# Reordering the tail of the first layer's pipeline over row tiles: the cross-partition carry matmul, the running sums of the last tiles, and the epilogue on the tensor, scalar and vector engines

A Trainium2 kernel in raw Bass, reviewed for correctness before it was run.

## The reference

~~~python
import numpy as np
import jax
import jax.numpy as jnp
def _softmax(x, axis=-1):
    return jax.nn.softmax(x, axis=axis)
def _gelu(x):
    return jax.nn.gelu(x, approximate=True)
def _silu(x):
    return jax.nn.silu(x)
def _sigmoid(x):
    return jax.nn.sigmoid(x)
def _layernorm(x, axis=-1, eps=1e-05):
    m = jnp.mean(x, axis=axis, keepdims=True)
    v = jnp.var(x, axis=axis, keepdims=True)
    return (x - m) / jnp.sqrt(v + eps)
def _scatter_add(tgt, idx, src, axis=0):
    return tgt.at[idx].add(src)
def _segment_sum(src, seg, n):
    return jax.ops.segment_sum(src, seg, n)
kernel_name = 'mk_gnn_resnorm_d2_gnn_r64_d3580a'
def setup_inputs(seed: int=0):
    np.random.seed(seed)
    _w = jnp.asarray
    def _rec_inputs():
        import jax
        import jax.numpy as jnp
        _gk = jax.random.key(seed)
        x = -0.000202 + 1 * jax.random.normal(jax.random.fold_in(_gk, 1), (50000, 128), jnp.float32)
        src = jax.random.randint(jax.random.fold_in(_gk, 2), (25000,), 0, 50000, jnp.int32)
        dst = jax.random.randint(jax.random.fold_in(_gk, 3), (25000,), 0, 50000, jnp.int32)
        _o = jnp.argsort(dst, stable=True)
        src = src[_o]
        dst = dst[_o]
        edge_attr3_4x1 = jax.random.uniform(jax.random.fold_in(_gk, 12), (25000, 4, 1), jnp.float32, 0.0, 1)
        edge_attr_70 = 0.000111316 + 1.00009 * jax.random.normal(jax.random.fold_in(_gk, 13), (25000, 70), jnp.float32)
        return (x, src, dst, edge_attr3_4x1, edge_attr_70)
    x, src, dst, edge_attr3_4x1, edge_attr_70 = _rec_inputs()
    def _L0_gnn_setup():
        import jax, jax.numpy as jnp
        import numpy as np
        N_NODES = 50000
        IN_C = 128
        OUT_C = 128
        EDGE_F = 65
        N_EDGES = 12500
        EDGE_ATTR_COLS = 70
        key = jax.random.key(seed)
        ks = jax.random.split(key, 10)
        fcat = 3 * IN_C + EDGE_F
        sc = lambda d: 1.0 / np.sqrt(d)
        return {'x': jax.random.normal(ks[0], (N_NODES, IN_C), dtype=jnp.float32), 'edge_index': jax.random.randint(ks[1], (2, N_EDGES), 0, N_NODES, dtype=jnp.int32), 'edge_attr': jax.random.normal(ks[2], (N_EDGES, EDGE_ATTR_COLS), dtype=jnp.float32), 'Wf': jax.random.normal(ks[3], (fcat, IN_C), dtype=jnp.float32) * sc(fcat), 'bf': jnp.zeros((IN_C,), dtype=jnp.float32), 'Wq': jax.random.normal(ks[4], (IN_C, IN_C), dtype=jnp.float32) * sc(IN_C), 'Wk': jax.random.normal(ks[5], (IN_C, IN_C), dtype=jnp.float32) * sc(IN_C), 'Wa': jax.random.normal(ks[6], (IN_C, 1), dtype=jnp.float32) * sc(IN_C), 'Wu': jax.random.normal(ks[7], (IN_C, OUT_C), dtype=jnp.float32) * sc(IN_C), 'bu': jnp.zeros((OUT_C,), dtype=jnp.float32)}
    _L0_gnn_all = _L0_gnn_setup()
    _L0_gnn_in = {k: v for k, v in _L0_gnn_all.items() if k in ('Wf', 'bf', 'Wq', 'Wk', 'Wa', 'Wu', 'bu')}
    del _L0_gnn_all
    def _L1_gnn_setup():
        import jax, jax.numpy as jnp
        import numpy as np
        N_NODES = 50000
        N_EDGES = 12500
        N_HEADS = 4
        FEAT = 128
        key = jax.random.key(seed)
        k1, k2, k3, k4 = jax.random.split(key, 4)
        h = jax.random.normal(k1, (N_NODES, FEAT), dtype=jnp.float32)
        e = jax.random.uniform(k2, (N_EDGES, N_HEADS, 1), dtype=jnp.float32)
        src = jax.random.randint(k3, (N_EDGES,), 0, N_NODES, dtype=jnp.int64)
        dst = jax.random.randint(k4, (N_EDGES,), 0, N_NODES, dtype=jnp.int64)
        return {'h': h, 'e': e, 'src': src, 'dst': dst}
    _L1_gnn_all = _L1_gnn_setup()
    _L1_gnn_in = {k: v for k, v in _L1_gnn_all.items() if k in ()}
    del _L1_gnn_all
    return {'x': x, 'src': src, 'dst': dst, 'edge_attr3_4x1': edge_attr3_4x1, 'edge_attr_70': edge_attr_70, 'L0_gnn_Wf': _L0_gnn_in['Wf'], 'L0_gnn_bf': _L0_gnn_in['bf'], 'L0_gnn_Wq': _L0_gnn_in['Wq'], 'L0_gnn_Wk': _L0_gnn_in['Wk'], 'L0_gnn_Wa': _L0_gnn_in['Wa'], 'L0_gnn_Wu': _L0_gnn_in['Wu'], 'L0_gnn_bu': _L0_gnn_in['bu']}
def reference(x, src, dst, edge_attr3_4x1, edge_attr_70, L0_gnn_Wf, L0_gnn_bf, L0_gnn_Wq, L0_gnn_Wk, L0_gnn_Wa, L0_gnn_Wu, L0_gnn_bu):
    import jax
    import jax.numpy as jnp
    def _L0_gnn_ref(x, edge_index, edge_attr, Wf, bf, Wq, Wk, Wa, Wu, bu):
        import jax, jax.numpy as jnp
        import numpy as np
        N_NODES = 50000
        IN_C = 128
        OUT_C = 128
        EDGE_F = 65
        N_EDGES = 12500
        EDGE_ATTR_COLS = 70
        src = edge_index[0]
        tgt = edge_index[1]
        ni = x[src]
        nj = x[tgt]
        mask = (edge_attr[:, 0:1] < 8).astype(x.dtype)
        fcat = jnp.concatenate([ni, nj, ni - nj, edge_attr[:, :EDGE_F]], axis=1)
        f = jax.nn.elu(fcat @ Wf + bf) * mask
        scale = IN_C ** (-0.5)
        q = ni @ Wq
        k = f @ Wk
        a = jnp.tanh(q * k * scale @ Wa)
        numerator = jnp.exp(a)
        a_sum = jax.ops.segment_sum(a, src, num_segments=N_NODES)
        denominator = jnp.exp(a_sum)[src]
        s = numerator / denominator
        z = s * f
        aggr = jax.ops.segment_sum(z, src, num_segments=N_NODES)
        return (x + aggr) @ Wu + bu
    def _L1_gnn_ref(h, e, src, dst):
        import jax, jax.numpy as jnp
        import numpy as np
        N_NODES = 50000
        N_EDGES = 12500
        N_HEADS = 4
        FEAT = 128
        N = h.shape[0]
        H = e.shape[-2]
        x = h.reshape(N, H, -1)
        src2 = jnp.concatenate([src, dst])
        dst2 = jnp.concatenate([dst, src])
        e2 = jnp.concatenate([e, e], axis=0)
        e_sum = jax.ops.segment_sum(e2, dst2, num_segments=N)
        e2 = e2 / e_sum[dst2]
        gamma = 0.0
        loop = jnp.arange(N, dtype=src.dtype)
        src3 = jnp.concatenate([src2, loop])
        dst3 = jnp.concatenate([dst2, loop])
        e3 = jnp.concatenate([e2, jnp.full((N, H, 1), gamma, dtype=e.dtype)], axis=0)
        e3 = jnp.where((src3 == dst3)[:, None, None], gamma, e3)
        def f(y):
            return jax.ops.segment_sum(y[src3] * e3, dst3, num_segments=N)
        dt = jnp.asarray(1.0, dtype=h.dtype)
        k1 = f(x)
        k2 = f(x + dt * k1 / 3)
        k3 = f(x + dt * (k2 - k1 / 3))
        k4 = f(x + dt * (k1 - k2 + k3))
        y = x + dt * 0.125 * (k1 + 3 * (k2 + k3) + k4)
        return y.reshape(N, -1)
    edge_index = jnp.stack([src, dst])
    x = _layernorm(x + _L0_gnn_ref(x, edge_index, edge_attr_70, L0_gnn_Wf, L0_gnn_bf, L0_gnn_Wq, L0_gnn_Wk, L0_gnn_Wa, L0_gnn_Wu, L0_gnn_bu), axis=-1)
    x = _layernorm(x + _L1_gnn_ref(x, edge_attr3_4x1, src, dst), axis=-1)
    return x
_drawn_inputs = setup_inputs
def setup_inputs(seed=0):
    import zlib
    import numpy as np
    out = dict(_drawn_inputs(seed))
    spreads = {'L0_gnn_bf': (0.0, 0.1), 'L0_gnn_bu': (0.0, 0.1)}
    factors = {'L0_gnn_Wq': 3.77, 'L0_gnn_Wk': 3.805, 'L0_gnn_Wa': 3.708}
    for name, (base, spread) in spreads.items():
        noise = np.random.default_rng([zlib.crc32(name.encode()), seed]).standard_normal(out[name].shape)
        drawn = base * np.exp(spread * noise) if base else spread * noise
        out[name] = jnp.asarray(drawn.astype(out[name].dtype))
    for name, factor in factors.items():
        out[name] = (out[name] * factor).astype(out[name].dtype)
    return out
~~~

## The kernel before

This version passed the check below.

Parts that the change does not touch are left out, as marked.

~~~python
from contextlib import ExitStack
import struct
import concourse.bass as bass
from concourse import mybir
F32 = mybir.dt.float32
I32 = mybir.dt.int32
ALU = mybir.AluOpType
ACT = mybir.ActivationFunctionType
N = 50000
E = 25000
D = 128
H = 4
HF = D // H
EF = 65
AF = 70
EPS = 1e-5
Q = 4
ST = Q * 128
NS = -(-E // ST)
LASTP = (E - (NS - 1) * ST) // Q
LP0 = LASTP // 16 * 16
assert LASTP * Q == E - (NS - 1) * ST
W = 264
FZ, FA, FE, FX = 1, 129, 130, 134
FAR = W - 1
NPT = 6
C = 392
M = 128 * C
B = 8
NB = C // B
SN = 512
EP, EC = 125, 200
MID = (N - 1) / 2
BIAS = 255.5
PAD_ID = 2 * E
PAD = struct.unpack("f", struct.pack("I", int(N - MID + BIAS) << 16 | PAD_ID))[0]
FAR_OFF = float(1 << 20)
FLIPS = {k: 2 if k == 9 else 1 for k in range(1, 17)}
EARLY = [(k, j) for k in range(1, 10) for j in range(k - 1, -1, -1)]
PER_STEP = 9
TURN0 = len(EARLY) // PER_STEP
TURNS = 14
SORT_STEPS = TURN0 + TURNS
AHEAD = 3
DECODE = SORT_STEPS - AHEAD
SORT2 = DECODE + 3
SPREAD = SORT2 + SORT_STEPS
LATE = SPREAD + 2
FAR_STEPS = 8
DR = 3
DC = N // 128 // DR
DMAIN = DC * DR * 128
DREST = N - DMAIN
DSLOTS = 44
def sort_before(k):
    return 1 + sum(FLIPS[i] + 2 * i + (2 if i >= 10 else 0) for i in range(1, k))
SORTED = sort_before(17)
# ... lines 58 to 65 left out
def build(nc, x, src, dst, e_in, Wf, bf, Wa, Wu, bu, x_t, ea_t, ea_0, wqk_in, out):
    rows_e = nc.dram_tensor("rows_e", (2 * E + 8, W), F32).ap()
    pairs = rows_e[0:2 * E, :].rearrange("(e r) w -> e (r w)", r=2)
    sorted_d = nc.dram_tensor("sorted_d", (128 * SN,), F32).ap()
    far_d = nc.dram_tensor("far_d", (128 * SN,), F32).ap()
    x1s = nc.dram_tensor("x1s", (M, D), F32).ap()
    da_d = nc.dram_tensor("da_d", (M, D + 1), F32).ap()
    res_d = nc.dram_tensor("res_d", (M, D), F32).ap()
    u = [nc.dram_tensor(f"u{i}", (M, D), F32).ap() for i in range(3)]
    total = [nc.dram_tensor(f"total{i}", (M, D), F32).ap() for i in range(2)]
    with ExitStack() as ctx:
        def sb(name, shape, dt=F32, stage=None):
            return (stage or ctx).enter_context(nc.sbuf_tensor(name, shape, dt))
        def sem(name):
            return ctx.enter_context(nc.semaphore(name))
        psum = ctx.enter_context(nc.psum_tensor("psum", [128, 4096], F32))
# ... lines 82 to 184 left out
        with nc.Block(no_gpsimd_drain=True) as block:
# ... lines 186 to 263 left out
            def _(g):
# ... lines 265 to 267 left out
                for s in range(NS):
# ... lines 269 to 282 left out
                    for r in range(2):
                        for j in range(Q):
                            g.indirect_dma_start(pt[i][:, j, r, FX:FX + D], None, x[:, :], bass.IndirectOffsetOnAxis(
                                ap=idx[:, r, s, j:j + 1], axis=0)).then_inc(x_in[i], 16)
                g.wait_ge(dec_set, 8)
                g.indirect_dma_start(x_first[:, :], None, x[:, :], bass.IndirectOffsetOnAxis(
# ... lines 289 to 291 left out
            def _(pe):
                pe.wait_ge(const_set, 3)
                pe.wait_ge(w_in, 80)
                pe.wait_ge(w_tc, 1)
                pe.matmul(side[:, 256:384], wqk_t[:, 0, :], wqk_t[:, 1, :], start=True, stop=True).then_inc(w_m, 1)
                def turn_step(s):
                    i = s % NPT
                    pe.wait_ge(x_in[i], (s // NPT + 1) * 128)
                    if s >= 1:
                        pe.wait_ge(turned_sb, s * 2)
# ... lines 302 to 338 left out
            def _(act):
# ... lines 340 to 377 left out
                def attention(s):
                    act.wait_ge(masked_set, s + 1)
                    act.activation(pt[s % NPT][:, :, 0, FA], masked[:, :], ACT.Tanh).then_inc(att_set, 1)
                    act.wait_ge(att_set, s + 1)
                    if s >= 1:
                        act.wait_ge(msg_w_set, s)
                    act.activation(exp_att[:, :], pt[s % NPT][:, :, 0, FA], ACT.Exp).then_inc(exp_set, 1)
                for s in range(NS):
                    par = s % 2
# ... lines 387 to 391 left out
                    if s >= 1:
                        act.wait_ge(ex_set, s)
                    act.activation(neg[:, :].rearrange("p (j f) -> p j f", j=Q), b_h[par], ACT.Relu, scale=-1.0).then_inc(neg_set, 1)
                    act.wait_ge(neg_set, s + 1)
                    if s >= 1:
                        act.wait_ge(act_set, s)
                    act.activation(ex[:, :], neg[:, :], ACT.Exp, scale=-1.0).then_inc(ex_set, 1)
                    for n, first in ((0, -AHEAD), (1, SORT2)):
                        if first + TURN0 <= s < first + SORT_STEPS:
# ... lines 401 to 404 left out
            def _(v):
# ... lines 406 to 441 left out
                def weights():
# ... lines 443 to 445 left out
                    v.tensor_tensor(w_src[:, 0, :], w_raw[:, 0, :], w_raw[:, 2, :], ALU.add).then_inc(w_set, 1)
                    v.tensor_tensor(w_dst[:, :], w_raw[:, 1, :], w_raw[:, 2, :], ALU.subtract).then_inc(w_set, 1)
                    v.wait_ge(w_m, 1)
                    v.tensor_copy(w_src[:, 1, :], side[:, 256:384]).then_inc(w_set, 1)
# ... lines 450 to 516 left out
                def decode():
# ... lines 518 to 533 left out
                    v.tensor_copy(idf[:, :], edge_id[:, :]).then_inc(dec_set, 1)
                    v.memset(cont[:, 0:1], 0.0).then_inc(dec_set, 1)
                    v.tensor_tensor(cont[:, 1:C], keyf[:, 1:C], keyf[:, 0:C - 1], ALU.is_equal).then_inc(dec_set, 1)
                    v.scalar_tensor_tensor(in_first[:, :], keyf[:, :], keyf[:, 0:1], ones[:, 0:C], ALU.is_equal, ALU.mult,
                                           accum_out=first_n[:, :]).then_inc(dec_set, 1)
# ... lines 539 to 559 left out
                def end_rows():
# ... lines 561 to 566 left out
                    v.tensor_scalar(not_last[:, C - 1:C], in_chain[:, :], 0.0, None, ALU.is_gt)
                    v.scalar_tensor_tensor(junk[:, 0, :], side[:, 128:256], 1.0, chain[:, :], ALU.mult, ALU.mult,
                                           accum_out=tail_row[:, :]).then_inc(end_set, 1)
                    v.wait_ge(end_set, 9)
                    v.scalar_tensor_tensor(end_f[:, 0:C - 1], cont[:, 1:C], FAR_OFF, row_f[:, 0:C - 1],
                                           ALU.mult, ALU.add).then_inc(end_set, 1)
                    v.scalar_tensor_tensor(end_f[:, C - 1:C], in_chain[:, :], 0.0, row_f[:, C - 1:C],
# ... lines 574 to 600 left out
                for s in range(NS):
# ... lines 602 to 614 left out
                    for j in range(Q):
                        c = slice(j * 128, (j + 1) * 128)
                        v.scalar_tensor_tensor(junk[:, j, :], act_f[par][:, c], -1.0, b_t[par][:, j, :], ALU.add, ALU.mult,
                                               accum_out=logit[:, j:j + 1]).then_inc(logit_set, 1)
# ... lines 619 to 623 left out
                    v.tensor_tensor(masked[:, :], logit[:, :], mask[:, s, :], ALU.mult).then_inc(masked_set, 1)
                    sorts = [(n, first) for n, first in ((0, -AHEAD), (1, SORT2)) if max(first, 0) <= s < first + SORT_STEPS]
                    for n, first in sorts:
                        sort_some(n, s - first, s)
                    if s == DECODE + 1:
                        chains()
                    if s == DECODE + 2:
                        end_rows()
                    if s == SPREAD:
                        far_ends()
                    if not sorts:
                        message_weights(s)
                    if s == DECODE:
                        decode()
        held.close()
        z_psum = [psum[:, i * 1024:(i + 1) * 1024] for i in range(2)]
        turned_psum = psum[:, 2048:3072]
        new_psum = psum[:, 3072:4096]
        wt = psum[:, 1024:1024 + (C - B) * H].rearrange("p (c h) -> p c h", h=H)
        wt_rest = sb("wt_rest", [128, B, H])
        inv = sb("inv", [128, C, H])
        cont_in = sb("cont_in", [128, C])
        inv_first = sb("inv_first", [128, H])
        cross_sum = sb("cross_sum", [128, D])
        far_row = sb("far_row", [128, C], I32)
        out_idx = sb("out_idx", [128, C], I32)
        fix_idx = sb("fix_idx", [128, 1], I32)
        goes_on = [sb(f"goes_on{i}", [128, B * D]) for i in range(2)]
        last_z = sb("last_z", [128, D + 1])
        cross = sb("cross", [128, D])
        rows_g = sb("rows_g", [128, D + 1])
        x_a = sb("x_a", [128, D])
        res1 = sb("res1", [128, D])
        new1 = sb("new1", [128, D])
        stats = sb("stats", [128, B, 6])
        stats1 = sb("fix_stats", [128, 6])
        mv1 = sb("fix_mv", [128, 2])
        log_v1, rstd1, shift1 = (sb(n, [128, 1]) for n in ("fix_log_v", "fix_rstd", "fix_shift"))
        mv = [sb(f"mv{i}", [128, B, 2]) for i in range(3)]
        log_v = [sb(f"log_v{i}", [128, B]) for i in range(2)]
        rstd = [sb(f"rstd{i}", [128, B]) for i in range(3)]
        shift = [sb(f"shift{i}", [128, B]) for i in range(3)]
        res = [sb(f"new_res{i}", [128, B, D]) for i in range(3)]
        normed = [sb(f"normed{i}", [128, B, D]) for i in range(3)]
# ... lines 668 to 670 left out
        NG = 5
        gs = [sb(f"gs{i}", [128, B, W], F32, stage) for i in range(NG)]
        da = [sb(f"da{i}", [128, B, D + 1], F32, stage) for i in range(3)]
        xa_t = [sb(f"rows_t{i}", [128, B * 128], F32, stage) for i in range(2)]
        a_run = sb("a_run", [128, C], F32, stage)
        far_f = sb("far_f", [128, C], F32, stage)
        differ = sb("differ", [128, C], F32, stage)
        skip = sb("skip", [128, C], F32, stage)
        skip1 = sb("skip1", [128, 1], F32, stage)
        e_last = sb("e_last", [128, H], F32, stage)
        e_carry = sb("e_carry", [128, H], F32, stage)
        decay1 = sb("decay1", [128, 1], F32, stage)
        x_a0 = sb("x_a0", [128, D], F32, stage)
        xa_t1 = sb("xa_t1", [128, 128], F32, stage)
        tail_junk = sb("tail_junk", [128, H, C], F32, stage)
        NP = NB + 1
        def wide(b):
            return B if b < NB - 1 else B // 2
        def first(b):
            return min(b * B, C - B) if b < NB else C - B // 2
        def halves(b):
            return sum(wide(k) // 4 for k in range(b + 1))
        def rows_landed(b):
            return (len(range(b % NG, NS, NPT)) * Q * 2 + times(b, NG) * B - (B - wide(b))) * 16
        def da_stored(b):
            return put_count(b % 3) + times(b, 3) * 16
        x1_out = [sem(f"s_x1_out{i}") for i in range(3)]
        (s_on, s_copied, s_first, s_run, s_last, s_a, s_dec, s_far, s_da, s_turned, s_turned_sb, s_mm, s_res,
         s_stat, s_mv, s_log, s_rstd, s_shift, s_normed) = (
             sem("s_" + n) for n in ("on", "copied", "first", "run", "last", "a", "dec", "far", "da", "turned",
                                     "turned_sb", "mm", "res", "stat", "mv", "log", "rstd", "shift", "normed"))
        f_carried, f_rows, f_dec, f_sum, f_turned, f_turned_sb, f_mm, f_norm, f_new, f_out, f_log = (
            sem("f_" + n) for n in ("carried", "rows", "dec", "sum", "turned", "turned_sb", "mm", "norm", "new", "out",
                                    "log"))
# ... lines 705 to 708 left out
        def sorted_rows(t, b, w=D):
            return t[0:M, :].rearrange("(p c) f -> p c f", c=C)[:, first(b):first(b) + wide(b), 0:w]
        def z_view(b):
            return z_psum[b % 2][:, 0:D * wide(b)].rearrange("p (f j) -> p f j", j=wide(b))
        def own_sync(sp):
            for b in range(NP + 2):
                if b < NP:
                    sp.wait_ge(s_da, b + 1)
                    sp.dma_start(sorted_rows(da_d, b, D + 1), da[b % 3][:, 0:wide(b), :]).then_inc(put_out[b % 3], 16)
                if b >= 2:
                    k = b - 2
                    sp.wait_ge(s_normed, k + 1)
                    sp.dma_start(sorted_rows(x1s, k), normed[k % 3][:, 0:wide(k), :]).then_inc(x1_out[k % 3], 16)
        def own_gpsimd(g):
            for b in range(NP):
                if b >= NG:
                    g.wait_ge(s_res, b - NG + 1)
                for j in range(wide(b)):
                    c = first(b) + j
                    g.indirect_dma_start(gs[b % NG][:, j, :], None, rows_e[:, :], bass.IndirectOffsetOnAxis(
                        ap=edge_id[:, c:c + 1], axis=0)).then_inc(x_in[b % NG], 16)
            for i in range(3):
                g.wait_ge(put_out[(NP - 1 - i) % 3], da_stored(NP - 1 - i))
            g.indirect_dma_start(rows_g[:, :], None, da_d[:, :], bass.IndirectOffsetOnAxis(
                ap=first_idx[:, 0:1], axis=0)).then_inc(f_rows, 16)
            for i in range(3):
                g.wait_ge(x1_out[(NP - 1 - i) % 3], times(NP - 1 - i, 3) * 16)
            g.wait_ge(f_new, 1)
            g.indirect_dma_start(x1s[:, :], bass.IndirectOffsetOnAxis(ap=first_idx[:, 0:1], axis=0),
                                 new1[:, :], None).then_inc(f_out, 16)
            g.wait_ge(f_out, 16)
        def own_tensor(pe):
            def update(b):
                if b >= 1:
                    pe.wait_ge(s_res, b)
                for i in range(wide(b) // 4):
                    pe.matmul(new_psum[:, i * 512:(i + 1) * 512], first_row[:, :],
                              bu8[:, 0:4, :].rearrange("p j f -> p (j f)"), start=True, stop=False)
                pe.wait_ge(s_turned_sb, halves(b))
                for j in range(wide(b)):
                    t = pe.matmul(new_psum[:, j * D:(j + 1) * D], xa_t[b % 2][:, j * 128:(j + 1) * 128], wu[:, :],
                                  start=False, stop=(j % 4 == 3))
                t.then_inc(s_mm, 1)
            for b in range(NP):
                if b >= 1:
                    update(b - 1)
                pe.wait_ge(s_da, b + 1)
                for j in range(wide(b)):
                    t = pe.transpose(turned_psum[:, j * 128:(j + 1) * 128], da[b % 3][:, j, 0:D], ident[:, :])
                    if j % 4 == 3:
                        t.then_inc(s_turned, 1)
            pe.wait_ge(s_last, NP + 1)
            pe.matmul(z_psum[1][:, 0:D + 1], chain[:, :], last_z[:, :], start=True, stop=True).then_inc(f_carried, 1)
            update(NP - 1)
            pe.wait_ge(f_sum, 3)
            pe.transpose(turned_psum[:, 0:128], x_a[:, :], ident[:, :]).then_inc(f_turned, 1)
            pe.matmul(turned_psum[:, 512:512 + D], first_row[:, :], bu8[:, 0, :], start=True, stop=False)
            pe.wait_ge(f_turned_sb, 1)
            pe.matmul(turned_psum[:, 512:512 + D], xa_t1[:, :], wu[:, :], start=False, stop=True).then_inc(f_mm, 1)
            pe.wait_ge(wt_set, 9)
            pe.matmul(z_psum[1][:, 512:512 + H], chain[:, :], e_last[:, :], start=True, stop=True
                      ).then_inc(last_done, 1)
        def own_scalar(act):
            act.preload_act_table_set("natural_log_exp_and_others")
            def pattern(b):
                if b == 0:
                    act.wait_ge(cont_set, 2)
                if b >= 2:
                    act.wait_ge(s_run, b - 1)
                act.copy(goes_on[b % 2][:, 0:D * wide(b)].rearrange("p (f j) -> p f j", j=wide(b)),
                         cont_in[:, first(b):first(b) + wide(b)].unsqueeze(1).to_broadcast([128, D, wide(b)])).then_inc(s_on, 1)
            def copy_rows(b):
                act.wait_ge(x_in[b % NG], rows_landed(b))
                if b >= 2:
                    act.wait_ge(s_da, b - 1)
                act.copy(z_view(b).rearrange("p f j -> p j f"), gs[b % NG][:, 0:wide(b), FZ:FZ + D]).then_inc(s_copied, 1)
            def root(b):
                act.wait_ge(s_mv, b + 1)
                act.activation(log_v[b % 2][:, 0:wide(b)], mv[b % 3][:, 0:wide(b), 1], ACT.Ln, bias=eps_t[:, 0:1]).then_inc(s_log, 1)
                act.wait_ge(s_log, b + 1)
                act.activation(rstd[b % 3][:, 0:wide(b)], log_v[b % 2][:, 0:wide(b)], ACT.Exp, scale=-0.5).then_inc(s_rstd, 1)
            pattern(0)
            copy_rows(0)
            for b in range(NP + 2):
                if 2 <= b <= NP:
                    root(b - 2)
                if b < NP:
                    act.wait_ge(s_a, b + 1)
                    if b >= 3:
                        act.wait_ge(put_out[b % 3], da_stored(b - 3))
                        act.wait_ge(s_turned, halves(b - 3))
                    act.activation(da[b % 3][:, 0:wide(b), D], a_run[:, first(b):first(b) + wide(b)], ACT.Exp, scale=-1.0
                                   ).then_inc(s_dec, 1)
                if 1 <= b <= NP:
                    for i in range(wide(b - 1) // 4):
                        act.wait_ge(s_turned, halves(b - 2) + i + 1)
                        if b >= 3:
                            act.wait_ge(s_mm, b - 2)
                        act.copy(xa_t[(b - 1) % 2][:, i * 512:(i + 1) * 512], turned_psum[:, i * 512:(i + 1) * 512]
                                 ).then_inc(s_turned_sb, 1)
                if b == NP:
                    act.wait_ge(f_carried, 1)
                    act.activation(decay1[:, :], z_psum[1][:, D:D + 1], ACT.Exp, scale=-1.0).then_inc(f_dec, 1)
                if b == NP + 1:
                    act.wait_ge(f_turned, 1)
                    act.copy(xa_t1[:, :], turned_psum[:, 0:128]).then_inc(f_turned_sb, 1)
                if b + 1 < NP:
                    copy_rows(b + 1)
                    pattern(b + 1)
                if b < NP:
                    act.copy(edge_s[:, first(b):first(b) + wide(b), :], gs[b % NG][:, 0:wide(b), FE:FE + H])
                if b == NP + 1:
                    root(b - 2)
                    act.wait_ge(f_norm, 3)
                    act.activation(log_v1[:, :], mv1[:, 1:2], ACT.Ln, bias=eps_t[:, 0:1]).then_inc(f_log, 1)
                    act.wait_ge(f_log, 1)
                    act.activation(rstd1[:, :], log_v1[:, :], ACT.Exp, scale=-0.5).then_inc(f_log, 1)
                if 2 <= b:
                    k = b - 2
                    act.wait_ge(s_shift, k + 1)
                    if k >= 3:
                        act.wait_ge(x1_out[k % 3], times(k - 3, 3) * 16)
                    for j in range(wide(k)):
                        t = act.activation(normed[k % 3][:, j, :], res[k % 3][:, j, :], ACT.Identity,
                                           bias=shift[k % 3][:, j:j + 1], scale=rstd[k % 3][:, j:j + 1])
                    t.then_inc(s_normed, 1)
            act.wait_ge(f_norm, 4)
            act.activation(new1[:, :], res1[:, :], ACT.Identity, bias=shift1[:, 0:1], scale=rstd1[:, 0:1]
                           ).then_inc(f_new, 1)
        def own_vector(v):
            v.tensor_tensor(wu_i[:, :], wu[:, :], ident[:, :], ALU.add).then_inc(wu_i_set, 1)
            v.tensor_copy(cont_in[:, :], cont[:, :]).then_inc(cont_set, 1)
            v.wait_ge(cont_set, 1)
            v.memset(cont_in[:, :].rearrange("p (b j) -> p b j", j=B)[:, :, 0], 0.0)
            v.memset(cont_in[:, C - B // 2:C - B // 2 + 1], 0.0).then_inc(cont_set, 1)
            def new_rows(b):
                v.wait_ge(s_mm, b + 1)
                if b >= 3:
                    v.wait_ge(s_normed, b - 2)
                v.tensor_tensor(res[b % 3][:, 0:wide(b), :], gs[b % NG][:, 0:wide(b), FX:FX + D],
                                new_psum[:, 0:wide(b) * D].rearrange("p (j f) -> p j f", f=D), ALU.add).then_inc(s_res, 1)
                v.wait_ge(s_res, b + 1)
                for j in range(wide(b)):
                    t = v.bn_stats(stats[:, j, :], res[b % 3][:, j, :])
                t.then_inc(s_stat, 1)
                v.wait_ge(s_stat, b + 1)
                for j in range(wide(b)):
                    t = v.bn_aggr(mv[b % 3][:, j, :], stats[:, j, :])
                t.then_inc(s_mv, 1)
            for b in range(NP + 2):
                if b < NP:
                    cols = slice(first(b), first(b) + wide(b))
                    z, zf = z_psum[b % 2], z_view(b)
                    v.wait_ge(x_in[b % NG], rows_landed(b))
                    if b >= 1:
                        v.wait_ge(s_a, b)
                    v.tensor_tensor_scan(a_run[:, cols], cont[:, cols], gs[b % NG][:, 0:wide(b), FA],
                                         a_run[:, first(b) - 1:first(b)] if b else 0.0, ALU.mult, ALU.add).then_inc(s_a, 1)
                    v.tensor_tensor(far_f[:, cols], gs[b % NG][:, 0:wide(b), 0], gs[b % NG][:, 0:wide(b), FAR], ALU.add
                                    ).then_inc(s_far, 1)
                    v.wait_ge(s_copied, b + 1)
                    if b >= 1:
                        v.wait_ge(s_last, b)
                        v.scalar_tensor_tensor(zf[:, :, 0], last_z[:, 0:D], cont[:, first(b):first(b) + 1], zf[:, :, 0],
                                               ALU.mult, ALU.add).then_inc(s_first, 1)
                        v.wait_ge(s_first, b)
                    v.wait_ge(s_on, b + 1)
                    v.tensor_tensor_scan(z[:, 0:D * wide(b)], goes_on[b % 2][:, 0:D * wide(b)], z[:, 0:D * wide(b)], 0.0, ALU.mult, ALU.add).then_inc(s_run, 1)
                    v.wait_ge(s_run, b + 1)
                    v.tensor_copy(last_z[:, 0:D], zf[:, :, wide(b) - 1]).then_inc(s_last, 1)
                    if b == NP - 1:
                        v.wait_ge(s_a, NP)
                        v.tensor_copy(last_z[:, D:D + 1], a_run[:, C - 1:C]).then_inc(s_last, 1)
                    v.wait_ge(s_dec, b + 1)
                    for j in range(wide(b)):
                        t = v.scalar_tensor_tensor(da[b % 3][:, j, 0:D], zf[:, :, j], da[b % 3][:, j, D:D + 1],
                                                   gs[b % NG][:, j, FX:FX + D], ALU.mult, ALU.add)
                    t.then_inc(s_da, 1)
                if b == NP + 1:
                    v.wait_ge(f_mm, 1)
                    v.tensor_tensor(res1[:, :], x_first[:, :], turned_psum[:, 512:512 + D], ALU.add).then_inc(f_norm, 1)
                    v.wait_ge(f_norm, 1)
                    v.bn_stats(stats1[:, :], res1[:, :]).then_inc(f_norm, 1)
                    v.wait_ge(f_norm, 2)
                    v.bn_aggr(mv1[:, :], stats1[:, :]).then_inc(f_norm, 1)
                if 2 <= b:
                    k = b - 2
                    v.wait_ge(s_rstd, k + 1)
                    v.scalar_tensor_tensor(shift[k % 3][:, 0:wide(k)], mv[k % 3][:, 0:wide(k), 0], -1.0, rstd[k % 3][:, 0:wide(k)],
                                           ALU.mult, ALU.mult).then_inc(s_shift, 1)
                if b == NP:
                    v.wait_ge(f_rows, 16)
                    v.wait_ge(f_dec, 1)
                    v.scalar_tensor_tensor(x_a0[:, :], z_psum[1][:, 0:D], rows_g[:, D:D + 1], rows_g[:, 0:D],
                                           ALU.mult, ALU.add).then_inc(f_sum, 1)
                    v.wait_ge(f_sum, 1)
                    v.tensor_tensor(x_a0[:, :], x_a0[:, :], x_first[:, :], ALU.subtract).then_inc(f_sum, 1)
                    v.wait_ge(f_sum, 2)
                    v.scalar_tensor_tensor(x_a[:, :], x_a0[:, :], decay1[:, 0:1], x_first[:, :], ALU.mult, ALU.add
                                           ).then_inc(f_sum, 1)
                if 1 <= b <= NP:
                    new_rows(b - 1)
            v.wait_ge(f_log, 2)
            v.scalar_tensor_tensor(shift1[:, :], mv1[:, 0:1], -1.0, rstd1[:, :], ALU.mult, ALU.mult).then_inc(f_norm, 1)
            v.wait_ge(s_far, NP)
            v.tensor_copy(far_row[:, :], far_f[:, :]).then_inc(far_row_set, 1)
            v.wait_ge(s_turned_sb, NB * 2)
            for h in range(H):
                v.tensor_tensor_scan(e_sum[:, h, :], cont[:, :], edge_s[:, :, h], 0.0, ALU.mult, ALU.add
                                     ).then_inc(wt_set, 1)
            v.tensor_tensor(differ[:, :], far_f[:, :], end_f[:, 0:C], ALU.not_equal).then_inc(wt_set, 1)
            v.wait_ge(wt_set, 5)
            for h in range(H):
                v.tensor_copy(e_last[:, h:h + 1], e_sum[:, h, C - 1:C]).then_inc(wt_set, 1)
            v.wait_ge(last_done, 1)
            v.tensor_copy(e_carry[:, :], z_psum[1][:, 512:512 + H]).then_inc(wt_set, 1)
            v.wait_ge(wt_set, 10)
            v.tensor_tensor(wt, edge_s[:, 0:C - B, :], differ[:, 0:C - B].unsqueeze(2).to_broadcast([128, C - B, H]),
                            ALU.mult)
            v.tensor_tensor(wt_rest[:, :, :], edge_s[:, C - B:C, :],
                            differ[:, C - B:C].unsqueeze(2).to_broadcast([128, B, H]), ALU.mult).then_inc(wt_set, 1)
# ... lines 930 to 952 left out
            v.wait_ge(idx_set, 4)
        flat = [t[:, :, :].rearrange("p j f -> p (j f)") for t in gs]
        gx = [flat[i][:, 0:B * D] for i in range(4)]
        tail_of = [flat[i][:, B * W - B * D:B * W].rearrange("p (j f) -> p j f", j=B) for i in range(NG)]
        xp = tail_of[0:3]
        tp = [*tail_of[3:5], flat[4][:, 0:B * D].rearrange("p (j f) -> p j f", j=B)]
        us = [t[:, :, :].rearrange("p j f -> p (j f)")[:, 0:B * D].rearrange("p (j f) -> p j f", j=B) for t in da]
        tn = [sb(f"tn{i}", [128, B, D]) for i in range(3)]
        z_all = z_psum[0]
        shared = bank[7].rearrange("p (j f) -> p j f", f=D)
        carry = bank[6][:, 0:D]
# ... lines 964 to 978 left out
        def d_shape(k):
            return (DREST, 1) if k == DC else (128, DR)
        def d_rows(a, k):
            if k == DC:
                return a[DMAIN:N, :].rearrange("(p r) f -> p r f", r=1)
            return a[0:DMAIN, :].rearrange("(p c r) f -> p c r f", p=128, r=DR)[:, k, :, :]
        def d_load(sp, k):
            if 0 <= k <= DC:
                P, RR = d_shape(k)
# ... lines 988 to 991 left out
        def d_store(sp, k):
            if 0 <= k <= DC:
                P, RR = d_shape(k)
                sp.wait_ge(d_normed_set, k + 1)
                sp.dma_start(d_rows(out, k), d_normed[k % 4][0:P, 0:RR, :]).then_inc(d_out[k % 4], 16)
        def d_tensor(pe, k):
            if k > DC:
                return
            P, RR = d_shape(k)
            if k == 0:
                pe.wait_ge(f_norm, 1)
                pe.wait_ge(wu_i_set, 1)
            pe.wait_ge(attr_in[k % 4], d_landed(k))
# ... lines 1005 to 1010 left out
        def d_scalar(act, k):
            if 3 <= k <= DC + 3:
                n = k - 3
                P, RR = d_shape(n)
                act.wait_ge(d_mv_set, n + 1)
                act.activation(d_log_v[n % 2][0:P, 0:RR], d_mv[n % 3][0:P, 0:RR, 1], ACT.Ln,
                               bias=eps2_t[0:P, 0:1], scale=1.0 + EPS / 4).then_inc(d_log, 1)
                act.wait_ge(d_log, n + 1)
                act.activation(d_rstd[n % 3][0:P, 0:RR], d_log_v[n % 2][0:P, 0:RR], ACT.Exp, scale=-0.5
                               ).then_inc(d_rstd_set, 1)
            if 4 <= k <= DC + 4:
                n = k - 4
                P, RR = d_shape(n)
# ... lines 1024 to 1030 left out
        def d_add(v, k):
            if 2 <= k <= DC + 2:
                n = k - 2
                P, RR = d_shape(n)
# ... lines 1035 to 1040 left out
        def d_statistics(v, k):
            if 2 <= k <= DC + 2:
                n = k - 2
                P, RR = d_shape(n)
# ... lines 1045 to 1048 left out
        def d_shifts(v, k):
            if 3 <= k <= DC + 3:
                n = k - 3
                P, RR = d_shape(n)
# ... lines 1053 to 1055 left out
        def d_moments(v, k):
            if 2 <= k <= DC + 2:
                n = k - 2
                P, RR = d_shape(n)
# ... lines 1060 to 1069 left out
        def o_root(act, k):
            act.wait_ge(o_mv, k + 1)
            act.activation(log_v[k % 2][:, :], mv[k % 3][:, :, 1], ACT.Ln, bias=eps_t[:, 0:1]).then_inc(o_log, 1)
            act.wait_ge(o_log, k + 1)
            act.activation(rstd[k % 3][:, :], log_v[k % 2][:, :], ACT.Exp, scale=-0.5).then_inc(o_rstd, 1)
        def o_scale(act, k):
            act.wait_ge(o_shift, k + 1)
# ... lines 1077 to 1111 left out
        PIECES = [(b, 0, B) for b in range(NB - 1)] + [(NB - 1, 0, B // 2), (NB - 1, B // 2, B)]
        NPC = len(PIECES)
        RUNS = 2 * NPC - 1
# ... lines 1115 to 1123 left out
        def hop(h):
# ... lines 1125 to 1194 left out
            def hop_gpsimd(g):
# ... lines 1196 to 1202 left out
                for b in range(NB):
                    if b >= 4:
                        g.wait_ge(z_set, done + b - 3)
                    for j in range(B):
                        c = b * B + j
                        g.indirect_dma_start(gx[b % 4][:, j * D:(j + 1) * D], None, source[:, :],
                                             bass.IndirectOffsetOnAxis(ap=far_row[:, c:c + 1], axis=0)
                                             ).then_inc(g_part if C - B <= c < C - B // 2 else g_in[b % 4], 16)
                    if h == 3 and b >= 4:
                        o_put(g, bound, b - 4)
# ... lines 1213 to 1220 left out
                else:
# ... lines 1222 to 1225 left out
                    g.indirect_dma_start(rows_g[:, 0:D], None, res_d[:, :], bass.IndirectOffsetOnAxis(
                        ap=first_idx[:, 0:1], axis=0)).then_inc(f_rows, 16)
                    o_put(g, bound, NB - 2)
                    o_put(g, bound, NB - 1)
# ... lines 1230 to 1235 left out
            def hop_tensor(pe):
# ... lines 1237 to 1239 left out
                pe.wait_ge(last_kept, (h + 1) * NPC)
                pe.matmul(carry, chain[:, :], last_z[:, 0:D], start=True, stop=True).then_inc(carried, 1)
            def summed_up(i, n):
                return n * RUNS + 1 + 2 * i
            def hop_scalar(act):
# ... lines 1245 to 1275 left out
                if h == 3:
                    o_root(act, NB - 1)
                    o_scale(act, NB - 2)
                    o_scale(act, NB - 1)
                    act.wait_ge(f_norm, 7)
                    act.activation(log_v1[:, :], mv1[:, 1:2], ACT.Ln, bias=eps_t[:, 0:1]).then_inc(f_log, 1)
                    act.wait_ge(f_log, 3)
                    act.activation(rstd1[:, :], log_v1[:, :], ACT.Exp, scale=-0.5).then_inc(f_log, 1)
                    act.wait_ge(f_norm, 8)
                    act.activation(new1[:, :], res1[:, :], ACT.Identity, bias=shift1[:, 0:1], scale=rstd1[:, 0:1]
                                   ).then_inc(f_new, 1)
            def hop_vector(v):
# ... lines 1288 to 1327 left out
                def keep_last(i):
                    b, c0, c1, z, zf = piece(i)
                    v.wait_ge(run_set, summed_up(i, h))
                    v.tensor_copy(last_z[:, 0:D], zf[:, :, c1 - c0 - 1]).then_inc(last_kept, 1)
                def divide(i):
                    b, c0, c1, z, zf = piece(i)
# ... lines 1334 to 1425 left out
                if h == 3:
                    o_shifts(v, b)
                    v.wait_ge(f_rows, 32)
                    v.wait_ge(x_set, 7)
                    v.wait_ge(o_normed, NB)
                    v.tensor_tensor(res1[:, :], rows_g[:, 0:D], cross_sum[:, :], ALU.add).then_inc(f_norm, 1)
                    v.wait_ge(f_norm, 5)
                    v.bn_stats(stats1[:, :], res1[:, :]).then_inc(f_norm, 1)
                    v.wait_ge(f_norm, 6)
                    v.bn_aggr(mv1[:, :], stats1[:, :]).then_inc(f_norm, 1)
                    v.wait_ge(f_log, 4)
                    v.scalar_tensor_tensor(shift1[:, :], mv1[:, 0:1], -1.0, rstd1[:, :], ALU.mult, ALU.mult
                                           ).then_inc(f_norm, 1)
            return hop_sync, hop_gpsimd, hop_tensor, hop_scalar, hop_vector
        hops = [hop(h) for h in range(4)]
# ... lines 1441 to 1468 left out
_INS = ['x', 'src', 'dst', 'edge_attr3_4x1', 'L0_gnn_Wf', 'L0_gnn_bf', 'L0_gnn_Wa', 'L0_gnn_Wu', 'L0_gnn_bu']
def kernel(**inputs):
# ... lines 1471 to 1476 left out
    for name in _INS:
        a = _np.ascontiguousarray(inputs[name])
        arrays[f"in_{name}_dram"] = a
        args.append(nc.dram_tensor(f"in_{name}_dram", a.shape, _mybir.dt.from_np(a.dtype), kind="ExternalInput").ap())
# ... lines 1481 to 1485 left out
    args.append(nc.dram_tensor("x_t_dram", x_t.shape, _mybir.dt.from_np(x_t.dtype), kind="ExternalInput").ap())
# ... lines 1487 to 1492 left out
    for name, a in more.items():
        arrays[name] = _np.ascontiguousarray(a)
        args.append(nc.dram_tensor(name, a.shape, _mybir.dt.from_np(a.dtype), kind="ExternalInput").ap())
    args.append(nc.dram_tensor("out_0_dram", (N, D), _mybir.dt.float32, kind="ExternalOutput").ap())
# ... lines 1497 to 1500 left out
~~~

## The change

The carry across partitions needs only the running sums of the last row tile, so the change computes the sums of the last two tiles early and issues the `chain` matmul before the last three updates instead of just before the last one. The carried row gets its own PSUM view, `carried_psum`, in the bank that the two half-width last tiles leave free. The vector loop is split into `sums`, `decayed_rows`, `shifts` and `new_rows`, and its last trips are written out by hand so that the fix of each partition's first row overlaps with the last tiles. The scalar engine copies the last tile's rows one step earlier to feed the early sums.

~~~diff
--- before.py
+++ after.py
@@ -638,8 +638,9 @@
         held.close()
         z_psum = [psum[:, i * 1024:(i + 1) * 1024] for i in range(2)]
         turned_psum = psum[:, 2048:3072]
         new_psum = psum[:, 3072:4096]
+        carried_psum = psum[:, 512:512 + D + 1]
         wt = psum[:, 1024:1024 + (C - B) * H].rearrange("p (c h) -> p c h", h=H)
         wt_rest = sb("wt_rest", [128, B, H])
         inv = sb("inv", [128, C, H])
         cont_in = sb("cont_in", [128, C])
@@ -749,17 +750,18 @@
                     t = pe.matmul(new_psum[:, j * D:(j + 1) * D], xa_t[b % 2][:, j * 128:(j + 1) * 128], wu[:, :],
                                   start=False, stop=(j % 4 == 3))
                 t.then_inc(s_mm, 1)
             for b in range(NP):
+                if b == NP - 2:
+                    pe.wait_ge(s_last, NP + 1)
+                    pe.matmul(carried_psum, chain[:, :], last_z[:, :], start=True, stop=True).then_inc(f_carried, 1)
                 if b >= 1:
                     update(b - 1)
                 pe.wait_ge(s_da, b + 1)
                 for j in range(wide(b)):
                     t = pe.transpose(turned_psum[:, j * 128:(j + 1) * 128], da[b % 3][:, j, 0:D], ident[:, :])
                     if j % 4 == 3:
                         t.then_inc(s_turned, 1)
-            pe.wait_ge(s_last, NP + 1)
-            pe.matmul(z_psum[1][:, 0:D + 1], chain[:, :], last_z[:, :], start=True, stop=True).then_inc(f_carried, 1)
             update(NP - 1)
             pe.wait_ge(f_sum, 3)
             pe.transpose(turned_psum[:, 0:128], x_a[:, :], ident[:, :]).then_inc(f_turned, 1)
             pe.matmul(turned_psum[:, 512:512 + D], first_row[:, :], bu8[:, 0, :], start=True, stop=False)
@@ -789,8 +791,11 @@
                 act.activation(rstd[b % 3][:, 0:wide(b)], log_v[b % 2][:, 0:wide(b)], ACT.Exp, scale=-0.5).then_inc(s_rstd, 1)
             pattern(0)
             copy_rows(0)
             for b in range(NP + 2):
+                if b == NP - 2:
+                    copy_rows(b + 1)
+                    pattern(b + 1)
                 if 2 <= b <= NP:
                     root(b - 2)
                 if b < NP:
                     act.wait_ge(s_a, b + 1)
@@ -807,13 +812,13 @@
                         act.copy(xa_t[(b - 1) % 2][:, i * 512:(i + 1) * 512], turned_psum[:, i * 512:(i + 1) * 512]
                                  ).then_inc(s_turned_sb, 1)
                 if b == NP:
                     act.wait_ge(f_carried, 1)
-                    act.activation(decay1[:, :], z_psum[1][:, D:D + 1], ACT.Exp, scale=-1.0).then_inc(f_dec, 1)
+                    act.activation(decay1[:, :], carried_psum[:, D:D + 1], ACT.Exp, scale=-1.0).then_inc(f_dec, 1)
                 if b == NP + 1:
                     act.wait_ge(f_turned, 1)
                     act.copy(xa_t1[:, :], turned_psum[:, 0:128]).then_inc(f_turned_sb, 1)
-                if b + 1 < NP:
+                if b + 1 < NP and b != NP - 2:
                     copy_rows(b + 1)
                     pattern(b + 1)
                 if b < NP:
                     act.copy(edge_s[:, first(b):first(b) + wide(b), :], gs[b % NG][:, 0:wide(b), FE:FE + H])
@@ -854,61 +859,76 @@
                 v.wait_ge(s_stat, b + 1)
                 for j in range(wide(b)):
                     t = v.bn_aggr(mv[b % 3][:, j, :], stats[:, j, :])
                 t.then_inc(s_mv, 1)
-            for b in range(NP + 2):
-                if b < NP:
-                    cols = slice(first(b), first(b) + wide(b))
-                    z, zf = z_psum[b % 2], z_view(b)
-                    v.wait_ge(x_in[b % NG], rows_landed(b))
-                    if b >= 1:
-                        v.wait_ge(s_a, b)
-                    v.tensor_tensor_scan(a_run[:, cols], cont[:, cols], gs[b % NG][:, 0:wide(b), FA],
-                                         a_run[:, first(b) - 1:first(b)] if b else 0.0, ALU.mult, ALU.add).then_inc(s_a, 1)
-                    v.tensor_tensor(far_f[:, cols], gs[b % NG][:, 0:wide(b), 0], gs[b % NG][:, 0:wide(b), FAR], ALU.add
-                                    ).then_inc(s_far, 1)
-                    v.wait_ge(s_copied, b + 1)
-                    if b >= 1:
-                        v.wait_ge(s_last, b)
-                        v.scalar_tensor_tensor(zf[:, :, 0], last_z[:, 0:D], cont[:, first(b):first(b) + 1], zf[:, :, 0],
-                                               ALU.mult, ALU.add).then_inc(s_first, 1)
-                        v.wait_ge(s_first, b)
-                    v.wait_ge(s_on, b + 1)
-                    v.tensor_tensor_scan(z[:, 0:D * wide(b)], goes_on[b % 2][:, 0:D * wide(b)], z[:, 0:D * wide(b)], 0.0, ALU.mult, ALU.add).then_inc(s_run, 1)
-                    v.wait_ge(s_run, b + 1)
-                    v.tensor_copy(last_z[:, 0:D], zf[:, :, wide(b) - 1]).then_inc(s_last, 1)
-                    if b == NP - 1:
-                        v.wait_ge(s_a, NP)
-                        v.tensor_copy(last_z[:, D:D + 1], a_run[:, C - 1:C]).then_inc(s_last, 1)
-                    v.wait_ge(s_dec, b + 1)
-                    for j in range(wide(b)):
-                        t = v.scalar_tensor_tensor(da[b % 3][:, j, 0:D], zf[:, :, j], da[b % 3][:, j, D:D + 1],
-                                                   gs[b % NG][:, j, FX:FX + D], ALU.mult, ALU.add)
-                    t.then_inc(s_da, 1)
-                if b == NP + 1:
-                    v.wait_ge(f_mm, 1)
-                    v.tensor_tensor(res1[:, :], x_first[:, :], turned_psum[:, 512:512 + D], ALU.add).then_inc(f_norm, 1)
-                    v.wait_ge(f_norm, 1)
-                    v.bn_stats(stats1[:, :], res1[:, :]).then_inc(f_norm, 1)
-                    v.wait_ge(f_norm, 2)
-                    v.bn_aggr(mv1[:, :], stats1[:, :]).then_inc(f_norm, 1)
-                if 2 <= b:
-                    k = b - 2
-                    v.wait_ge(s_rstd, k + 1)
-                    v.scalar_tensor_tensor(shift[k % 3][:, 0:wide(k)], mv[k % 3][:, 0:wide(k), 0], -1.0, rstd[k % 3][:, 0:wide(k)],
-                                           ALU.mult, ALU.mult).then_inc(s_shift, 1)
-                if b == NP:
-                    v.wait_ge(f_rows, 16)
-                    v.wait_ge(f_dec, 1)
-                    v.scalar_tensor_tensor(x_a0[:, :], z_psum[1][:, 0:D], rows_g[:, D:D + 1], rows_g[:, 0:D],
-                                           ALU.mult, ALU.add).then_inc(f_sum, 1)
-                    v.wait_ge(f_sum, 1)
-                    v.tensor_tensor(x_a0[:, :], x_a0[:, :], x_first[:, :], ALU.subtract).then_inc(f_sum, 1)
-                    v.wait_ge(f_sum, 2)
-                    v.scalar_tensor_tensor(x_a[:, :], x_a0[:, :], decay1[:, 0:1], x_first[:, :], ALU.mult, ALU.add
-                                           ).then_inc(f_sum, 1)
-                if 1 <= b <= NP:
+            def sums(b):
+                cols = slice(first(b), first(b) + wide(b))
+                z, zf = z_psum[b % 2], z_view(b)
+                v.wait_ge(x_in[b % NG], rows_landed(b))
+                if b >= 1:
+                    v.wait_ge(s_a, b)
+                v.tensor_tensor_scan(a_run[:, cols], cont[:, cols], gs[b % NG][:, 0:wide(b), FA],
+                                     a_run[:, first(b) - 1:first(b)] if b else 0.0, ALU.mult, ALU.add).then_inc(s_a, 1)
+                v.tensor_tensor(far_f[:, cols], gs[b % NG][:, 0:wide(b), 0], gs[b % NG][:, 0:wide(b), FAR], ALU.add
+                                ).then_inc(s_far, 1)
+                v.wait_ge(s_copied, b + 1)
+                if b >= 1:
+                    v.wait_ge(s_last, b)
+                    v.scalar_tensor_tensor(zf[:, :, 0], last_z[:, 0:D], cont[:, first(b):first(b) + 1], zf[:, :, 0],
+                                           ALU.mult, ALU.add).then_inc(s_first, 1)
+                    v.wait_ge(s_first, b)
+                v.wait_ge(s_on, b + 1)
+                v.tensor_tensor_scan(z[:, 0:D * wide(b)], goes_on[b % 2][:, 0:D * wide(b)], z[:, 0:D * wide(b)], 0.0,
+                                     ALU.mult, ALU.add).then_inc(s_run, 1)
+                v.wait_ge(s_run, b + 1)
+                v.tensor_copy(last_z[:, 0:D], zf[:, :, wide(b) - 1]).then_inc(s_last, 1)
+                if b == NP - 1:
+                    v.wait_ge(s_a, NP)
+                    v.tensor_copy(last_z[:, D:D + 1], a_run[:, C - 1:C]).then_inc(s_last, 1)
+            def decayed_rows(b):
+                v.wait_ge(s_dec, b + 1)
+                for j in range(wide(b)):
+                    t = v.scalar_tensor_tensor(da[b % 3][:, j, 0:D], z_view(b)[:, :, j], da[b % 3][:, j, D:D + 1],
+                                               gs[b % NG][:, j, FX:FX + D], ALU.mult, ALU.add)
+                t.then_inc(s_da, 1)
+            def shifts(k):
+                v.wait_ge(s_rstd, k + 1)
+                v.scalar_tensor_tensor(shift[k % 3][:, 0:wide(k)], mv[k % 3][:, 0:wide(k), 0], -1.0, rstd[k % 3][:, 0:wide(k)],
+                                       ALU.mult, ALU.mult).then_inc(s_shift, 1)
+            for b in range(NP - 2):
+                sums(b)
+                decayed_rows(b)
+                if b >= 2:
+                    shifts(b - 2)
+                if b == NP - 3:
+                    sums(NP - 2)
+                    sums(NP - 1)
+                if b >= 1:
                     new_rows(b - 1)
+            decayed_rows(NP - 2)
+            shifts(NP - 4)
+            decayed_rows(NP - 1)
+            new_rows(NP - 3)
+            shifts(NP - 3)
+            new_rows(NP - 2)
+            shifts(NP - 2)
+            v.wait_ge(f_rows, 16)
+            v.wait_ge(f_dec, 1)
+            v.scalar_tensor_tensor(x_a0[:, :], carried_psum[:, 0:D], rows_g[:, D:D + 1], rows_g[:, 0:D],
+                                   ALU.mult, ALU.add).then_inc(f_sum, 1)
+            v.wait_ge(f_sum, 1)
+            v.tensor_tensor(x_a0[:, :], x_a0[:, :], x_first[:, :], ALU.subtract).then_inc(f_sum, 1)
+            v.wait_ge(f_sum, 2)
+            v.scalar_tensor_tensor(x_a[:, :], x_a0[:, :], decay1[:, 0:1], x_first[:, :], ALU.mult, ALU.add
+                                   ).then_inc(f_sum, 1)
+            new_rows(NP - 1)
+            v.wait_ge(f_mm, 1)
+            v.tensor_tensor(res1[:, :], x_first[:, :], turned_psum[:, 512:512 + D], ALU.add).then_inc(f_norm, 1)
+            v.wait_ge(f_norm, 1)
+            v.bn_stats(stats1[:, :], res1[:, :]).then_inc(f_norm, 1)
+            v.wait_ge(f_norm, 2)
+            v.bn_aggr(mv1[:, :], stats1[:, :]).then_inc(f_norm, 1)
+            shifts(NP - 1)
             v.wait_ge(f_log, 2)
             v.scalar_tensor_tensor(shift1[:, :], mv1[:, 0:1], -1.0, rstd1[:, :], ALU.mult, ALU.mult).then_inc(f_norm, 1)
             v.wait_ge(s_far, NP)
             v.tensor_copy(far_row[:, :], far_f[:, :]).then_inc(far_row_set, 1)
~~~

## The check

The check is the build for the chip, then a run in the instruction-level simulator with its race detector on. The run must end, and the outputs must be finite and agree with the reference within bounds. The ways it can end:

A. it passes
B. a data race: two accesses to the same memory (SBUF, PSUM or DRAM) that nothing orders, a PSUM bank conflict among them
C. a semaphore race: a wait that different increments can meet, or an increment or clear that is not ordered with a wait and can change what the wait sees
D. deadlock or hang: instructions wait on each other for ever, whether the build finds the cycle, the simulator stops, or the run times out
E. NaN or inf turns up in an output or on the way
F. wrong values: finite, but they differ from the reference by more than the check allows
G. a read of memory that was never written or still holds another tile's data, or an access out of bounds
H. the build refuses the kernel: no space, an operand or instruction that the hardware rules do not allow, or a check of the builder such as low-precision accumulation
I. the chip stops the program with an error

## The review, before the run

Sizes: C = 392 and B = 8, so NB = 49 and NP = 50. Tiles 0 to 47 are 8 wide; tiles 48 and 49 are 4 wide. `halves(47)` = 96 and `halves(49)` = 98.

**PSUM of the carry.** `carried_psum` is columns 512 to 640, inside bank 1. Tile 48 uses `z_psum[0][:, 0:512]`, bank 0, and tile 49 uses bank 2. The last user of bank 1 is tile 46, whose reads end in `decayed_rows(46)`. PE has already passed `pe.wait_ge(s_da, b + 1)` with value 47. The 129 columns fit one bank, and `start=True` clears bits in bank 1 only. Safe.

**`last_z`.** `s_last` gets 50 row copies and one copy of column D, 51 in all, matching `pe.wait_ge(s_last, NP + 1)`. Nothing in this phase writes `last_z` afterwards. Safe.

**Early sums.** In vector trip 47, `sums(48)` needs `s_copied` 49 and `s_on` 49, which scalar trip 47 issues. `sums(49)` needs 50 of each, which the new block at the start of scalar trip 48 issues. That block waits for `s_da` 48 and `s_run` 48, both met by tile 47. The gather of tile 49 needs `s_res` 45, from `new_rows(44)`. PE holds `update(47)` behind the carry, but `new_rows(46)` needs only `update(46)`, issued in PE trip 47. No cycle here.

**Buffers.** `goes_on[1]` is rewritten after `s_run` 48, `z_psum[1]` after `s_da` 48, and `da[0]` after `put_out` and `s_turned` for tile 45. Safe.

**Hand-written tail, vector against scalar.** This deserves the least trust. The vector order after the loop is `decayed_rows(48)`, `shifts(46)`, `decayed_rows(49)`, `new_rows(47)`. The scalar order within a trip is unchanged: `root(b - 2)` first, then the Exp that increments `s_dec`.

- Scalar trip 48: `root(46)` waits for `s_mv` 47. The loop's last `new_rows(46)` supplies it. The Exp brings `s_dec` to 49. The turned copies bring `s_turned_sb` to 96. The final scaling waits for `s_shift` 47.
- Vector: `decayed_rows(48)` passes on `s_dec` 49, and `shifts(46)` passes on `s_rstd` 47, bringing `s_shift` to 47. The vector engine then enters `decayed_rows(49)` and waits at `v.wait_ge(s_dec, b + 1)` for 50.
- Scalar trip 49: `root(47)` waits at `act.wait_ge(s_mv, b + 1)` for 48. Only `new_rows(47)` makes that increment, through `t.then_inc(s_mv, 1)`. The Exp that would bring `s_dec` to 50 stands after this wait on the same engine.

The vector engine thus waits for the 50th `s_dec` before it issues `new_rows(47)`. The scalar engine waits for the 48th `s_mv` before it issues the 50th `s_dec`. `s_dec` has exactly one increment per tile and `s_mv` one per `new_rows`, so nothing else can satisfy either wait.

The old loop did not have this cycle: trip 48 ended with `new_rows(47)` before trip 49 reached its `s_dec` wait. Putting `new_rows(NP - 3)` ahead of `decayed_rows(NP - 1)`, or moving the scalar Exp of trip 49 ahead of its `root`, would open it.

The other engines then stop too. PE stops at `update(48)` on `s_res` 48, sync on `s_da` 50, and gpsimd on the last `put_out` count.

**Could something fail earlier?** Up to this point the accesses keep the orders of the passing version or the ones shown above. The moved arithmetic is identical, so values would not change. The new operands are ordinary fp32 views within one bank, so a build refusal is unlikely.

Chances: A 2%, B 2%, C 1%, D 93%, E 0.5%, F 0.5%, G 0.5%, H 0.5%, I 0%.

Forecast: D.

## The result

The version deadlocked.

~~~text
DeadlockException: Deadlock detected!
simulate(): machine quiescent with 46 timeline(s) still parked — deadlock:
  core 0 I-15723: parked on SemWait { wait: SyncWait { sync_type: semaphore, id: 179, ant_name: Some("s_mv"), wait_mode: sem_ge_imm, wait_value: Some(48), wait_reg: None }, receive_overhead_ns: 8 }
  core 0 I-15725: parked on DeviceAcquire { device: Engine { engine: Activation, component: WAIT_STAGE }, role: OTHER, parts: DeviceParts { mask: 65535, mode: 0 } }
  core 0 I-15728: parked on DeviceAcquire { device: Engine { engine: Activation, component: WAIT_STAGE }, role: OTHER, parts: DeviceParts { mask: 65535, mode: 0 } }
  core 0 I-20876: parked on SemWait { wait: SyncWait { sync_type: semaphore, id: 171, ant_name: Some("s_dec"), wait_mode: sem_ge_imm, wait_value: Some(50), wait_reg: None }, receive_overhead_ns: 7 }
  core 0 I-20877: parked on DeviceAcquire { device: Engine { engine: DVE, component: WAIT_STAGE }, role: OTHER, parts: DeviceParts { mask: 65535, mode: 0 } }
  core 0 I-20878: parked on DeviceAcquire { device: Engine { engine: DVE, component: WAIT_STAGE }, role: OTHER, parts: DeviceParts { mask: 65535, mode: 0 } }
  core 0 I-20879: parked on DeviceAcquire { device: Engine { engine: DVE, component: WAIT_STAGE }, role: OTHER, parts: DeviceParts { mask: 65535, mode: 0 } }
  core 0 I-20881: parked on DeviceAcquire { device: Engine { engine: DVE, component: WAIT_STAGE }, role: OTHER, parts: DeviceParts { mask: 65535, mode: 0 } }
  core 0 I-28638: parked on DeviceAcquire { device: Engine { engine: PE, component: WAIT_STAGE }, role: OTHER, parts: DeviceParts { mask: 65535, mode: 0 } }
  core 0 I-28638: parked on SemWait { wait: SyncWait { sync_type: semaphore, id: 177, ant_name: Some("s_res"), wait_mode: sem_ge_imm, wait_value: Some(48), wait_reg: None }, receive_overhead_ns: 29 }
  core 0 I-28640: parked on DeviceAcquire { device: Engine { engine: PE, component: WAIT_STAGE }, role: OTHER, parts: DeviceParts { mask: 65535, mode: 0 } }
  core 0 I-28641: parked on DeviceAcquire { device: Engine { engine: PE, component: WAIT_STAGE }, role: OTHER, parts: DeviceParts { mask: 65535, mode: 0 } }
  core 0 I-28642: parked on DeviceAcquire { device: Engine { engine: PE, component: WAIT_STAGE }, role: OTHER, parts: DeviceParts { mask: 65535, mode: 0 } }
  core 0 I-28643: parked on DeviceAcquire { device: Engine { engine: PE, component: WAIT_STAGE }, role: OTHER, parts: DeviceParts { mask: 65535, mode: 0 } }
  core 0 I-28645: parked on DeviceAcquire { device: Engine { engine: PE, component: WAIT_STAGE }, role: OTHER, parts: DeviceParts { mask: 65535, mode: 0 } }
[cut]
~~~

## The repair

A later version passed the same check. Against the failing version:

~~~diff
--- before.py
+++ after.py
@@ -783,33 +783,37 @@
                 act.wait_ge(x_in[b % NG], rows_landed(b))
                 if b >= 2:
                     act.wait_ge(s_da, b - 1)
                 act.copy(z_view(b).rearrange("p f j -> p j f"), gs[b % NG][:, 0:wide(b), FZ:FZ + D]).then_inc(s_copied, 1)
             def root(b):
                 act.wait_ge(s_mv, b + 1)
                 act.activation(log_v[b % 2][:, 0:wide(b)], mv[b % 3][:, 0:wide(b), 1], ACT.Ln, bias=eps_t[:, 0:1]).then_inc(s_log, 1)
                 act.wait_ge(s_log, b + 1)
                 act.activation(rstd[b % 3][:, 0:wide(b)], log_v[b % 2][:, 0:wide(b)], ACT.Exp, scale=-0.5).then_inc(s_rstd, 1)
+            def decay(b):
+                act.wait_ge(s_a, b + 1)
+                if b >= 3:
+                    act.wait_ge(put_out[b % 3], da_stored(b - 3))
+                    act.wait_ge(s_turned, halves(b - 3))
+                act.activation(da[b % 3][:, 0:wide(b), D], a_run[:, first(b):first(b) + wide(b)], ACT.Exp, scale=-1.0
+                               ).then_inc(s_dec, 1)
             pattern(0)
             copy_rows(0)
             for b in range(NP + 2):
                 if b == NP - 2:
                     copy_rows(b + 1)
                     pattern(b + 1)
                 if 2 <= b <= NP:
                     root(b - 2)
-                if b < NP:
-                    act.wait_ge(s_a, b + 1)
-                    if b >= 3:
-                        act.wait_ge(put_out[b % 3], da_stored(b - 3))
-                        act.wait_ge(s_turned, halves(b - 3))
-                    act.activation(da[b % 3][:, 0:wide(b), D], a_run[:, first(b):first(b) + wide(b)], ACT.Exp, scale=-1.0
-                                   ).then_inc(s_dec, 1)
+                if b < NP - 1:
+                    decay(b)
+                if b == NP - 2:
+                    decay(b + 1)
                 if 1 <= b <= NP:
                     for i in range(wide(b - 1) // 4):
                         act.wait_ge(s_turned, halves(b - 2) + i + 1)
                         if b >= 3:
                             act.wait_ge(s_mm, b - 2)
                         act.copy(xa_t[(b - 1) % 2][:, i * 512:(i + 1) * 512], turned_psum[:, i * 512:(i + 1) * 512]
                                  ).then_inc(s_turned_sb, 1)
                 if b == NP:
                     act.wait_ge(f_carried, 1)
~~~

## Which parts matter

Each of these was run through the same check:

- only the part of the repair at lines 792 to 792 (from `pattern(0)`) of the failing version: deadlocked, as before

## Why

**Sizes.** `NB` is 392 / 8 = 49 and `NP` is 50, so the last tiles are 48 and 49. `s_dec` gets one increment per tile, from the scalar engine's Exp into column D of `da`. `s_mv` gets one increment per call of `new_rows`, from the vector engine.

**Vector order after the change.** The hand-written tail issues, in this order:

- `decayed_rows(NP - 2)`, tile 48, which waits for `s_dec` 49.
- `shifts(NP - 4)`, tile 46.
- `decayed_rows(NP - 1)`, tile 49, whose `v.wait_ge(s_dec, b + 1)` asks for 50.
- `new_rows(NP - 3)`, tile 47, whose last `bn_aggr` brings `s_mv` to 48.

**Scalar order.** The change leaves the order of `root` and the Exp alone. Each trip from 2 to 49 calls `root(b - 2)` and issues the Exp that increments `s_dec` after it. In trip 49, `root(47)` starts with `act.wait_ge(s_mv, b + 1)`, which asks for 48. The Exp that would bring `s_dec` to 50 comes later in the same stream.

**The cycle.** The vector engine stops at `s_dec` 50, ahead of the only code that raises `s_mv` to 48. The scalar engine stops at `s_mv` 48, ahead of the only code that raises `s_dec` to 50. Neither semaphore has another source in this phase.

The tool shows both: an Activation instruction parked on `s_mv` with `wait_value: Some(48)`, and I-20876 parked on `s_dec` with `wait_value: Some(50)`, with DVE instructions queued behind it. PE is a victim. I-28638 waits for `s_res` 48, which matches `update(48)` at the start of PE trip 49, and `new_rows(47)` makes that increment too.

In the old loop the vector engine ended trip 48 with `new_rows(47)` and reached the wait for `s_dec` 50 only in trip 49. The old order therefore matched the scalar engine's.

**What the repair does.** It moves the Exp and its three waits into `decay(b)`. The loop calls it for `b < NP - 1`, and calls `decay(b + 1)` in trip 48. The 50th `s_dec` increment now stands before `root(47)` in the scalar stream. The vector engine can finish tile 49, reach `new_rows(47)` and raise `s_mv` to 48, which lets scalar trip 49 proceed.

The waits of `decay(49)` can be met in trip 48:

- `s_a` 50 comes from `sums(NP - 1)`, issued in vector trip 47.
- The `put_out` wait is for the store of tile 46.
- `s_turned` 94 is `halves(46)`, from PE trip 46.

None of these depends on `new_rows(47)`. The waits that guard `da[1]` are kept, and `s_dec` still gets one increment per tile in tile order. This removes the cycle; it does not hide it from the checker.

**Which lines matter.** The hunk at `pattern(0)` alone only defines `decay` and never calls it; that run deadlocked as before. The cure is the second hunk, which replaces the inline Exp by the two guarded calls, and within it the call under `if b == NP - 2:`. The call under `if b < NP - 1:` does what the inline code did for the earlier tiles. The definition is needed only so that both places can call it.

**Not settled.** Two smaller changes would break the same cycle by the code: putting `new_rows(NP - 3)` before `decayed_rows(NP - 1)`, or issuing the Exp ahead of `root` in scalar trip 49. Both are not run. The tool's list is cut, so the places where sync and gpsimd stopped come from the code alone.

## On a chip

A chip would hang as well: the two engines run separate in-order streams, and each would wait for an increment that stands later in the other's stream. The Trainium skill's page "Debugging Trainium Hangs" names an unsatisfiable set of semaphore waits as a cause of kernel hangs; no run on a chip is shown.

## The review in hindsight

The review was right, in the letter and in the cause. The deciding step was to write the vector tail and the scalar trips side by side with real counts. Scalar trip 49 needs `s_mv` 48 before its Exp, and the vector engine needs `s_dec` 50 before `new_rows(47)`. The tool reported those two waits with those two values, and PE on `s_res` 48 as the review said.

The review also compared the old loop, where `new_rows(47)` came before the `s_dec` wait of trip 49. That tied the cycle to the reordering.

Of the two ways out that it named, the later version took a form of the second: the Exp of tile 49 goes ahead of `root(47)`, but one trip earlier, in trip 48. The exact forms in the review are not run. No real flaw shows in it.

## What to carry to other kernels

When work on one engine is reordered, write out the other engines' streams for the same trips and check each wait that moved. The increment it needs must not stand behind a wait that only the moved engine's later code can satisfy. Totals that balance prove nothing here: `s_dec` and `s_mv` had the right number of increments, and only their order against the waits was wrong. If one engine's last trips are pulled forward, check where each producer they need stands on its own engine, and move, with its guarding waits, any that would now come too late; here the copies and patterns of the last tile were moved, but its Exp was not.
